# A change to a kernel

A Trainium2 kernel in raw Bass. Each change is traced through the code before it is run; then its result is given, and at the end why.

## The inputs

From the reference program:

~~~python
kernel_name = 'mk_perceiver_d1_seqx_r2_a5fb83'
~~~

The reference program's inputs, by name, type and shape:

~~~text
x: float32 [1, 256, 1024]
ctx_2048: float32 [1, 25088, 1024]
mask_BxS2_bk0: bool [1, 25088]
L0_attn_Wqa: float32 [1024, 256]
L0_attn_Wqb: float32 [256, 3072]
L0_attn_Wkva: float32 [1024, 320]
L0_attn_Wkvb: float32 [256, 4096]
L0_attn_Wout: float32 [2048, 1024]
L0_ffn_gate_w: float32 [1024, 8]
L0_ffn_w1: float32 [8, 1024, 4096]
L0_ffn_b1: float32 [8, 4096]
L0_ffn_w2: float32 [8, 4096, 1024]
L0_ffn_b2: float32 [8, 1024]
L0_ffn_wd: float32 [8, 1024, 32]
L0_ffn_wu: float32 [8, 32, 1024]
L0_ffn_sw1: float32 [1024, 4096]
L0_ffn_sb1: float32 [4096]
L0_ffn_sw2: float32 [4096, 1024]
L0_ffn_sb2: float32 [1024]
L0_ffn_swd: float32 [1024, 32]
L0_ffn_swu: float32 [32, 1024]
~~~

## The kernel

This version passes the check below. Parts that the changes do not touch are left out, as marked.

~~~python
from contextlib import ExitStack
import concourse.bass as bass
from concourse import mybir
F32 = mybir.dt.float32
F32R = mybir.dt.float32r
BF16 = mybir.dt.bfloat16
I32 = mybir.dt.int32
U32 = mybir.dt.uint32
U8 = mybir.dt.uint8
ALU = mybir.AluOpType
ACT = mybir.ActivationFunctionType
X = mybir.AxisListType.X
P = 128
D = 1024
TOK = 256
NT = TOK // P
NC = D // P
HALF = 512
KEYS = 25088
NBLK = KEYS // HALF
KJ = HALF // P
NLIST = 56
H = 16
NOPE = 128
ROPE = 64
QH = NOPE + ROPE
RANK = 256
NR = RANK // P
E = 8
TOPK = 2
CAP = int(TOK * 1.25 / E)
SLOTS = TOPK * CAP
F = 4096
NF = F // P
AR = 32
TILE = 4096
HT = TILE // 2
STEPS = F // HALF
RAW = 6
SPLIT = 3
ROUND = [("s1", 0), ("w1", 0)] + [x for k in range(1, STEPS) for x in (("w1", k), ("w2", k - 1))]\
    + [("s2", 0), ("w2", STEPS - 1)]
NHALF = 2 * len(ROUND)
assert NHALF % RAW == 0 and NHALF % SPLIT == 0
FIRST_HALF = {tile: 2 * n for n, tile in enumerate(ROUND)}
COMBINE = 9
COMB_BANKS = (4, 3, 7, 2)
TURN = 3
S_BANKS = (5, 6, 7, 0)
NEG = -1e30
SCALE = QH ** -0.5
EPS = 1e-5
C_ID, C_UP, C_CAUS = 0, 128, 256
C_COS, C_SIN = 384, 448
C_I8, C_I40, C_BNO = 512, 520, 560
NCONST = 560 + NBLK
def build(nc, x, ctx, mask, Wqa, Wqb, Wkva, Wkvb, Wout, gate_w, w1, b1, w2, b2, wd, wu,
          sw1, sb1, sw2, sb2, swd, swu, consts, out):
    with ExitStack() as stack:
        def sb(name, shape, dt=F32):
            return stack.enter_context(nc.sbuf_tensor(name, shape, dt))
        def sem(name):
            return stack.enter_context(nc.semaphore(name))
        x_sb = sb("x_sb", [P, NT, D])
# ... lines 65 to 91 left out
        slot_w = sb("slot_w", [SLOTS, E])
        slot_w_e = sb("slot_w_e", [SLOTS, 1])
# ... lines 94 to 123 left out
        def sb_early(name, shape, dt=F32):
            return early.enter_context(nc.sbuf_tensor(name, shape, dt))
# ... lines 126 to 128 left out
        h = projecting.enter_context(nc.sbuf_tensor("h", [P, 2 * NT * D], F32))
        hN = h[:, 0:NT * D].rearrange("p (t d) -> p t d", t=NT)
        hT = h[:, NT * D:2 * NT * D].rearrange("p (c t) -> p c t", c=NC)
        def part_of(memory):
            def part(at, shape, rows=P):
                n = 1
                for s in shape:
                    n *= s
                v = memory[0:rows, at:at + n]
                if len(shape) == 2:
                    return v.rearrange("p (a b) -> p a b", a=shape[0])
                if len(shape) == 3:
                    return v.rearrange("p (a b c) -> p a b c", a=shape[0], b=shape[1])
                return v
            return part
        part = part_of(arena)
# ... lines 145 to 169 left out
        projecting.close()
        attn_s = [sb_early(f"attn_{n}", [P, 2, TOK], F32R) for n in ("hi", "lo")]
        wout_s = [sb_early(f"wout_{n}", [P, 2, D], F32R) for n in ("hi", "lo")]
        early.close()
        hT_s = [sb(f"hT_{n}", [P, NC, TOK], F32R) for n in ("hi", "lo")]
        w_s = [sb(f"w_{n}", [P, SPLIT, HT], F32R) for n in ("hi", "lo")]
        raw = sb("raw", [P, RAW, HT])
        sel = sb("sel", [P, NT, E * SLOTS])
        xs_s = [sb(f"xs_{n}", [P, NC, SLOTS], F32R) for n in ("hi", "lo")]
        hid_s = [sb(f"hid_{n}", [P, 2, 4, SLOTS], F32R) for n in ("hi", "lo")]
        shid_s = [sb(f"shid_{n}", [P, 4, TOK], F32R) for n in ("hi", "lo")]
        y_s = [sb(f"y_{n}", [SLOTS, 2, HALF], F32R) for n in ("hi", "lo")]
        ct_e = sb("ct_e", [SLOTS, TOK], F32R)
        late = sb("late", [P, 8464])
        late_part = part_of(late)
        fN = late_part(0, [NT, D])
        a_sb = late_part(6992, [HALF], rows=SLOTS)
        fT = late_part(2048, [NC, TOK])
        combT = late_part(2048, [E, TOK], rows=SLOTS)
        selw = late_part(4096, [NT, E * SLOTS])
        shid = late_part(4096, [4, TOK])
        xs = late_part(7824, [NC, SLOTS])
        hid = late_part(7504, [4, SLOTS])
        wd_sb = late_part(5376, [NC, AR])
        wub_sb = late_part(5632, [2, HALF], rows=AR + 1)
        ga = late_part(6656, [SLOTS], rows=AR + 1)
        gs = late_part(6736, [TOK], rows=AR + 1)
        ps = stack.enter_context(nc.psum_tensor("ps", [P, 8, HALF], F32))
        consts_in, x_in, mask_in, small_in = sem("consts_in"), sem("x_in"), sem("mask_in"), sem("small_in")
        dve_chain = sem("dve_chain")
        ones_set, constb_set = sem("ones_set"), sem("constb_set")
        any_ready, any_ps, list_ready = sem("any_ready"), sem("any_ps"), sem("list_ready")
        b1_ps, b1T_ready = sem("b1_ps"), sem("b1T_ready")
        ln_var_ready = [sem(f"ln_var_ready{n}") for n in range(3)]
        ln_sd_ready = [sem(f"ln_sd_ready{n}") for n in range(3)]
        ln_h_ready = [sem(f"ln_h_ready{n}") for n in range(3)]
        lnT_ps = [sem(f"lnT_ps{n}") for n in range(3)]
# ... lines 207 to 231 left out
        wout_used = sem("wout_used")
        x2_ready = sem("x2_ready")
        gate_ps, g_neg_ready, g_exp_ready = sem("gate_ps"), sem("g_neg_ready"), sem("g_exp_ready")
        onehot_ready, pos_ps, sel_ready = sem("onehot_ready"), sem("pos_ps"), sem("sel_ready")
        combT_ps, combT_ready = sem("combT_ps"), sem("combT_ready")
        gate_in, swd_used = sem("gate_in"), sem("swd_used")
        norm_hi, norm_lo = sem("norm_hi"), sem("norm_lo")
        raw_in = [sem(f"raw_in{s}") for s in range(RAW)]
        w_hi_done, w_lo_done, w_used = sem("w_hi_done"), sem("w_lo_done"), sem("w_used")
        wd_in, wub_in = sem("wd_in"), sem("wub_in")
        gather_ps, xs_hi_done, xs_ready = sem("gather_ps"), sem("xs_hi_done"), sem("xs_ready")
        adapt_ps, ga_ready, gs_ready = sem("adapt_ps"), sem("ga_ready"), sem("gs_ready")
        a_copied, a_turned = sem("a_copied"), sem("a_turned")
        gelu_done, b1e_ready = sem("gelu_done"), sem("b1e_ready")
        hid_hi_done, hid_ready = sem("hid_hi_done"), sem("hid_ready")
        sgelu_done, shid_hi_done, shid_ready = sem("sgelu_done"), sem("shid_hi_done"), sem("shid_ready")
        slot_w_ps, y_hi_done = sem("slot_w_ps"), sem("y_hi_done")
        y_ps, y_ready, ct_ready = sem("y_ps"), sem("y_ready"), sem("ct_ready")
        comb_ps, comb_added, sh_added = sem("comb_ps"), sem("comb_added"), sem("sh_added")
        sh_ps, out_ready, out_stored = sem("sh_ps"), sem("out_ready"), sem("out_stored")
        ctx_v = ctx.rearrange("(b p j) d -> b p j d", p=P, j=KJ)
        mask_rows_v = mask.rearrange("(b n) -> b n", n=HALF)
        out_v = out.rearrange("a (t p) d -> p (a t) d", p=P)
        def half_source(e, n):
            (kind, k), x = ROUND[n // 2], n % 2
            if kind == "w1":
                return w1[bass.ds(e, 1)].rearrange("a (c p) f -> p (a c) f", p=P)[:, 4 * x:4 * x + 4, k * HALF:(k + 1) * HALF]
            if kind == "w2":
                return w2[bass.ds(e, 1)].rearrange("a (k x j p) d -> k x p (a j) d", x=2, j=2, p=P)[k, x]
            if kind == "s1":
                return sw1.rearrange("(c p) (s x f) -> s x p c f", p=P, s=STEPS, x=2)[bass.ds(e, 1), x]\
                    .rearrange("a p c f -> (a p) c f")
            return sw2.rearrange("(s x j p) d -> s x p j d", x=2, j=2, p=P)[bass.ds(e, 1), x].rearrange("a p j d -> (a p) j d")
        def half_view(v, n):
            return v.rearrange("p (c f) -> p c f", c={"w1": 4, "w2": 2, "s1": 8, "s2": 2}[ROUND[n // 2][0]])
        out_sb = late_part(4096, [NT, D])
        block = stack.enter_context(nc.Block())
        @block.sync
        def _(sp):
            sp.dma_start(mask_blocks[:, :], mask_rows_v[1:1 + NBLK, :]).then_inc(mask_in, 16)
            sp.dma_start(cst[:, :], consts).then_inc(consts_in, 16)
            sp.dma_start(x_sb[:, :, :], x.rearrange("a (t p) d -> p (a t) d", p=P)).then_inc(x_in, 16)
            sp.dma_start(b1_raw[:, 0:2, :], b1.rearrange("e (f q) -> (e f) q", q=P).rearrange("(a r) q -> r a q", r=P))\
                .then_inc(small_in, 16)
# ... lines 276 to 293 left out
            for s in range(4):
                sp.dma_start(wout_sb[:, 4 * s:4 * s + 4, :],
                             Wout[s * HALF:(s + 1) * HALF, :].rearrange("(h p) n -> p h n", p=P)).then_inc(wout_in[s], 16)
            sp.wait_ge(qk_ps, H)
            for n in range(RAW):
                sp.dma_start(half_view(raw[:, n, :], n), half_source(0, n)).then_inc(raw_in[n], 16)
            sp.wait_ge(x2_ready, NT * 2)
            sp.dma_start(wd_sb, swd.rearrange("(c p) r -> p c r", p=P)).then_inc(wd_in, 16)
            sp.dma_start(wub_sb[0:AR].rearrange("p a b -> p (a b)"), wu[0]).then_inc(wub_in, 16)
            sp.dma_start(wub_sb[AR:AR + 1].rearrange("p a b -> p (a b)"), b2[0:1, :]).then_inc(wub_in, 16)
            sp.wait_ge(adapt_ps, 1)
            sp.dma_start(wd_sb, wd[0].rearrange("(c p) r -> p c r", p=P)).then_inc(wd_in, 16)
            def load(e, n, source_e, m):
                sp.wait_ge(w_lo_done, NHALF * e + n + 1)
                sp.dma_start(half_view(raw[:, m % RAW, :], m), half_source(source_e, m)).then_inc(raw_in[m % RAW], 16)
            with sp.Fori(0, E - 1) as e:
                for n in range(NHALF):
                    if n + RAW < NHALF:
                        load(e, n, e, n + RAW)
                    else:
                        load(e, n, e + 1, n + RAW - NHALF)
                    if n == 10:
                        sp.wait_ge(adapt_ps, e + 2)
                        sp.dma_start(wd_sb, wd[bass.ds(e + 1, 1)].rearrange("a (c p) r -> p (a c) r", p=P)).then_inc(wd_in, 16)
                sp.wait_ge(y_ps, e + 2)
                sp.dma_start(wub_sb[0:AR].rearrange("p a b -> p (a b)"),
                             wu[bass.ds(e + 1, 1)].rearrange("a r d -> (a r) d")).then_inc(wub_in, 16)
                sp.dma_start(wub_sb[AR:AR + 1].rearrange("p a b -> p (a b)"), b2[bass.ds(e + 1, 1), :])\
                    .then_inc(wub_in, 16)
            for n in range(NHALF - RAW):
                load(E - 1, n, E - 1, n + RAW)
            sp.wait_ge(y_ps, E + 1)
            sp.dma_start(wub_sb[0:AR].rearrange("p a b -> p (a b)"), swu).then_inc(wub_in, 16)
            sp.dma_start(wub_sb[AR:AR + 1].rearrange("p a b -> p (a b)"), sb2.rearrange("(a d) -> a d", a=1))\
                .then_inc(wub_in, 16)
            for t in range(NT):
                for a in range(2):
                    sp.wait_ge(out_ready, 2 * t + a + 1)
                    sp.dma_start(out_v[:, t, a * HALF:(a + 1) * HALF], out_sb[:, t, a * HALF:(a + 1) * HALF])\
                        .then_inc(out_stored, 16)
            sp.wait_ge(out_stored, 16 * NT * 2)
        @block.scalar
        def _(act):
            def layernorm_sd(n):
                act.wait_ge(ln_var_ready[n], 1)
                nc.scalar.activation(ln_sd[:, :], ln_var[:, :], ACT.Sqrt).then_inc(ln_sd_ready[n], 1)
            def layernorm_drain(n, scale, hT=hT):
                for t in range(NT):
                    act.wait_ge(lnT_ps[n], 2 * t + 1)
                    nc.scalar.activation(hT[:, 0:4, t * P:(t + 1) * P], ps[:, 2 * t, :].rearrange("p (c q) -> p c q", c=4),
                                         ACT.Copy, scale=scale).then_inc(lnT_act[n], 1)
# ... lines 345 to 351 left out
            with act.Fori(0, pairs) as i:
# ... lines 353 to 356 left out
                for q in range(NT):
# ... lines 358 to 361 left out
                    act.wait_ge(t_filled[0], 10 * i + 8 + q + 1)
                    nc.scalar.activation(probT[:, q, 0:HALF], ps[:, 4, :], ACT.Copy).then_inc(t_drained[0], 1)
            layernorm_sd(1)
            layernorm_drain(1, 1.0)
            act.wait_ge(proj_ps, 1)
            nc.scalar.activation(qaT, ps[:, 4, :].rearrange("p (k t) -> p k t", k=NR), ACT.Copy).then_inc(qaT_ready, 1)
            def queries_turned(t):
                act.wait_ge(qpeT_ps, t + 1)
                nc.scalar.activation(q_peT[:, :, t * P:(t + 1) * P],
                                     ps[:, 2 * t:2 * t + 2, :].rearrange("p b (h q) -> p (b h) q", h=4), ACT.Copy)\
                    .then_inc(qpeT_ready, 1)
# ... lines 373 to 403 left out
            def gathered_hi(count):
                act.wait_ge(gather_ps, count)
                nc.scalar.activation(xs_s[0][:, :, :].rearrange("p (a c) s -> p a (c s)", a=2), ps[:, 0:2, 0:4 * SLOTS],
                                     ACT.Copy).then_inc(xs_hi_done, 1)
                nc.scalar.activation(xs.rearrange("p (a c) s -> p a (c s)", a=2), ps[:, 0:2, 0:4 * SLOTS], ACT.Copy)\
                    .then_inc(xs_hi_done, 1)
            def weigh_hi(count):
                act.wait_ge(y_ps, count)
                act.wait_ge(ct_ready, count)
                nc.scalar.activation(y_s[0][:, :, :], ps[0:SLOTS, 3:5, :], ACT.Copy, scale=slot_w_e[:, 0:1]).then_inc(y_hi_done, 1)
            def half(e, n):
                at = NHALF * e + n
                act.wait_ge(raw_in[n % RAW], 16 * (NHALF // RAW * e + n // RAW + 1))
                act.wait_ge(w_used, at + 1)
                nc.scalar.activation(w_s[0][:, n % SPLIT, :], raw[:, n % RAW, :], ACT.Copy).then_inc(w_hi_done, 1)
                if n == 3:
                    act.wait_ge(w_used, NHALF * e + 2 + SPLIT)
                    act.wait_ge(b1e_ready, e + 1)
                    for j in range(4):
                        last = nc.scalar.activation(shid[:, j, :], ps[:, 5 + j // 2, (j % 2) * TOK:(j % 2 + 1) * TOK],
                                                    ACT.Gelu, bias=b1_e[:, NF + j:NF + j + 1])
                    last.then_inc(sgelu_done, 1)
                if n == 4:
                    act.wait_ge(adapt_ps, e + 2)
                    nc.scalar.activation(ga[0:AR, :], ps[0:AR, 7, 0:SLOTS], ACT.Gelu).then_inc(ga_ready, 1)
                if n == 5:
                    act.wait_ge(sgelu_done, e + 1)
                    nc.scalar.activation(shid_s[0][:, :, :], shid, ACT.Copy).then_inc(shid_hi_done, 1)
                for k in range(STEPS):
                    first = FIRST_HALF["w1", k]
                    if n == first + 3:
                        act.wait_ge(w_used, NHALF * e + first + 2 + SPLIT)
                        nc.scalar.activation(a_sb, ps[0:SLOTS, k % 2, :], ACT.Copy).then_inc(a_copied, 1)
                    if n == first + 4:
                        act.wait_ge(a_turned, STEPS * e + k + 1)
                        for j in range(4):
                            last = nc.scalar.activation(hid[:, j, :], ps[:, 2, j * SLOTS:(j + 1) * SLOTS], ACT.Gelu,
                                                        bias=b1_e[:, 4 * k + j:4 * k + j + 1])
                        last.then_inc(gelu_done, 1)
# ... lines 443 to 446 left out
            for t in range(NT):
                nc.scalar.activation(hT_s[0][:, :, t * P:(t + 1) * P], fT[:, :, t * P:(t + 1) * P], ACT.Copy)\
                    .then_inc(norm_hi, 1)
            act.sem_inc(gelu_done, 1)
            half(0, 0)
            half(0, 1)
            act.wait_ge(g_neg_ready, 1)
            for t in range(NT):
                nc.scalar.activation(g_exp[:, t, :], ps[:, 4, t * E:(t + 1) * E], ACT.Exp, bias=g_neg[:, t:t + 1],
                                     accum_out=g_sum[:, t:t + 1]).then_inc(g_exp_ready, 1)
            act.wait_ge(adapt_ps, 1)
            nc.scalar.activation(gs[0:AR, :], ps[0:AR, 7, 0:TOK], ACT.Gelu).then_inc(gs_ready, 1)
            gathered_hi(1)
            act.wait_ge(norm_lo, NT)
            for n in range(4):
                bank = COMB_BANKS[n]
                act.wait_ge(combT_ps, n + 1)
                nc.scalar.activation(combT[:, 2 * n:2 * n + 2, :],
                                     ps[0:SLOTS, bank, :].rearrange("p (e t) -> p e t", e=2), ACT.Copy).then_inc(combT_ready, 1)
            weigh_hi(1)
            with act.Fori(0, E - 1) as e:
                for n in range(2, NHALF):
                    half(e, n)
                for n in range(2):
                    half(e + 1, n)
                weigh_hi(e + 2)
                gathered_hi(e + 2)
            for n in range(2, NHALF):
                half(E - 1, n)
            weigh_hi(E + 1)
        @block.vector
        def _(dve):
            chain = [0]
            def link(ins):
                chain[0] += 1
                ins.then_inc(dve_chain, 1)
                dve.wait_ge(dve_chain, chain[0])
            def layernorm(n, hN=hN):
                for t in range(NT):
                    for a in range(2):
                        last = nc.vector.bn_stats(ln_st[:, t, a, :], x_sb[:, t, a * HALF:(a + 1) * HALF])
                link(last)
                for t in range(NT):
                    last = nc.vector.bn_aggr(ln_mv[:, t, :], ln_st[:, t, :, :].rearrange("p a s -> p (a s)"))
                link(last)
                nc.vector.tensor_scalar(ln_var[:, :], ln_mv[:, :, 1], EPS, None, ALU.add).then_inc(ln_var_ready[n], 1)
                dve.wait_ge(ln_sd_ready[n], 1)
                link(nc.vector.reciprocal(ln_rs[:, :], ln_sd[:, :]))
                for t in range(NT):
                    nc.vector.tensor_scalar(hN[:, t, :], x_sb[:, t, :], ln_mv[:, t, 0:1], ln_rs[:, t:t + 1],
                                            ALU.subtract, ALU.mult).then_inc(ln_h_ready[n], 1)
            def layernorm_drain(n, scale, hT=hT):
                for t in range(NT):
                    dve.wait_ge(lnT_ps[n], 2 * t + 2)
                    nc.vector.tensor_scalar(hT[:, 4:8, t * P:(t + 1) * P],
                                            ps[:, 2 * t + 1, :].rearrange("p (c q) -> p c q", c=4),
                                            scale, None, ALU.mult).then_inc(lnT_dve[n], 1)
            nc.vector.memset(onesf[:, :], 1.0).then_inc(ones_set, 1)
            nc.vector.memset(onesb[:, :], 1.0).then_inc(ones_set, 1)
# ... lines 506 to 533 left out
            with dve.Fori(0, pairs) as i:
                for b in range(2):
                    dve.wait_ge(mrow_in[b], 16 * i + 16)
                    nc.vector.tensor_scalar(bias_row[0:1, b, :].rearrange("o (j p) -> o j p", j=KJ),
                                            mask_row[0:1, b, :].rearrange("o (p j) -> o j p", j=KJ),
                                            -NEG, NEG, ALU.mult, ALU.add).then_inc(bias_ready, 1)
                for b in range(2):
                    for c in range(1, NC, 2):
# ... lines 542 to 556 left out
                for q in range(NT):
                    dve.wait_ge(t_filled[1], 10 * i + 8 + q + 1)
                    nc.vector.tensor_copy(probT[:, q, HALF:2 * HALF], ps[:, 5, :]).then_inc(t_drained[1], 1)
                for q in range(NT):
                    one = slice(q, q + 1)
# ... lines 562 to 568 left out
                    nc.vector.scalar_tensor_tensor(out=acc, in0=acc, scalar=alpha[:, one], in1=ps[:, bank:bank + 2, :],
                                                   op0=ALU.mult, op1=ALU.add).then_inc(o_added[q], 1)
            for q in range(NT):
                dve.wait_ge(o_added[q], pairs + 1)
# ... lines 573 to 582 left out
            def rotate(out_even, out_odd, even, odd, cosv, sinv, shape):
                n = shape[0] * shape[1]
                tmp = [rope_tmp[:, k, 0:n].rearrange("p (a b) -> p a b", a=shape[0]) for k in range(4)]
                nc.vector.tensor_tensor(tmp[0], even, cosv, ALU.mult)
                nc.vector.tensor_tensor(tmp[1], odd, sinv, ALU.mult)
                nc.vector.tensor_tensor(tmp[2], even, sinv, ALU.mult)
                link(nc.vector.tensor_tensor(tmp[3], odd, cosv, ALU.mult))
                nc.vector.tensor_tensor(out_even, tmp[0], tmp[1], ALU.subtract)
                return nc.vector.tensor_tensor(out_odd, tmp[2], tmp[3], ALU.add)
# ... lines 592 to 609 left out
            for s in range(H + 4):
                if 0 <= s - 1 < H:
# ... lines 612 to 620 left out
                    nc.vector.tensor_scalar(p_sb[:, g % 2, 1:3, :], p_sb[:, g % 2, 1:3, :], s_inv[:, g % 2, 1:2], None,
                                            ALU.mult).then_inc(hp_ready, 1)
                if 0 <= s - 2 < H:
                    g = s - 2
# ... lines 625 to 642 left out
            def gathered_lo(count):
                dve.wait_ge(xs_hi_done, 2 * count)
                nc.vector.tensor_tensor(xs_s[1][:, :, :].rearrange("p (a c) s -> p a (c s)", a=2), ps[:, 0:2, 0:4 * SLOTS],
                                        xs_s[0][:, :, :].bitcast(F32).rearrange("p (a c) s -> p a (c s)", a=2), ALU.subtract)\
                    .then_inc(xs_ready, 1)
            def weigh_lo(count):
                dve.wait_ge(y_hi_done, count)
                nc.vector.scalar_tensor_tensor(out=y_s[1][:, :, :], in0=ps[0:SLOTS, 3:5, :], scalar=slot_w_e[:, 0:1],
                                               in1=y_s[0][:, :, :].bitcast(F32), op0=ALU.mult, op1=ALU.subtract).then_inc(y_ready, 1)
            def add_expert(e, rows):
                for r in rows:
                    dve.wait_ge(comb_ps, 4 * e + r + 1)
                    to = x_sb[:, r // 2, (r % 2) * HALF:(r % 2 + 1) * HALF]
                    nc.vector.tensor_tensor(to, to, ps[:, (5, 6, 7, 5)[r], :], ALU.add).then_inc(comb_added, 1)
            def half(e, n):
                at = NHALF * e + n
                dve.wait_ge(w_hi_done, at + 1)
                nc.vector.tensor_tensor(w_s[1][:, n % SPLIT, :], raw[:, n % RAW, :], w_s[0][:, n % SPLIT, :].bitcast(F32),
                                        ALU.subtract).then_inc(w_lo_done, 1)
                if n == 0:
                    dve.wait_ge(gelu_done, STEPS * e + 1)
                    nc.vector.tensor_copy(b1_e[:, 0:NF], b1T[:, bass.ds(e * NF, NF)])
                    nc.vector.tensor_copy(b1_e[:, NF:NF + 4], b1T[:, bass.ds(e * 4 + E * NF, 4)]).then_inc(b1e_ready, 1)
                for k in range(STEPS):
                    if n == FIRST_HALF["w1", k] + 4:
                        dve.wait_ge(gelu_done, STEPS * e + k + 2)
                        nc.vector.tensor_copy(hid_s[0][:, k % 2, :, :], hid).then_inc(hid_hi_done, 1)
                        dve.wait_ge(hid_hi_done, STEPS * e + k + 1)
                        nc.vector.tensor_tensor(hid_s[1][:, k % 2, :, :], hid, hid_s[0][:, k % 2, :, :].bitcast(F32),
                                                ALU.subtract).then_inc(hid_ready, 1)
                if n in (7, 9):
                    dve.wait_ge(shid_hi_done, e + 1)
                    two = slice(n - 7, n - 5)
                    nc.vector.tensor_tensor(shid_s[1][:, two, :], shid[:, two, :], shid_s[0][:, two, :].bitcast(F32),
                                            ALU.subtract).then_inc(shid_ready, 1)
                if n == COMBINE + 2:
                    add_expert(e, (0, 1, 2))
                if n == COMBINE + 5:
                    add_expert(e, (3,))
                    nc.vector.tensor_copy(slot_w_e[:, :], slot_w[:, bass.ds(e, 1)])
                    nc.vector.tensor_copy(ct_e[:, :], combT[:, bass.ds(e, 1), :].rearrange("p a t -> p (a t)"))\
                        .then_inc(ct_ready, 1)
            def add_shared(e):
                dve.wait_ge(w_used, NHALF * e + FIRST_HALF["s2", 0] + 2 + SPLIT)
                for r in range(2 * NT):
                    to = x_sb[:, r // 2, (r % 2) * HALF:(r % 2 + 1) * HALF]
                    nc.vector.scalar_tensor_tensor(out=to, in0=ps[:, S_BANKS[r], :], scalar=0.2, in1=to,
                                                   op0=ALU.mult, op1=ALU.add).then_inc(sh_added, 1)
            layernorm(2, fN)
            nc.vector.memset(ga[AR:AR + 1, :], 1.0)
            nc.vector.memset(gs[AR:AR + 1, :], 1.0)
            nc.vector.memset(ct_e[:, :].bitcast(F32), 0.0)
            nc.vector.memset(slot_w_e[:, :], 0.0)
            layernorm_drain(2, 1.0, fT)
            dve.wait_ge(norm_hi, NT)
            for t in range(NT):
                at = (slice(None), slice(None), slice(t * P, (t + 1) * P))
                nc.vector.tensor_tensor(hT_s[1][at], fT[at], hT_s[0][at].bitcast(F32), ALU.subtract).then_inc(norm_lo, 1)
            dve.wait_ge(b1T_ready, 1)
            half(0, 0)
            dve.wait_ge(gate_ps, 1)
            link(nc.vector.tensor_reduce(g_max[:, :], ps[:, 4, 0:NT * E].rearrange("p (t e) -> p t e", t=NT), X, ALU.max))
            nc.vector.tensor_scalar(g_neg[:, :], g_max[:, :], -1.0, None, ALU.mult).then_inc(g_neg_ready, 1)
            dve.wait_ge(g_exp_ready, NT)
            link(nc.vector.reciprocal(g_inv[:, :], g_sum[:, :]))
            for t in range(NT):
                last = nc.vector.tensor_scalar(probs[:, t, :], g_exp[:, t, :], g_inv[:, t:t + 1], None, ALU.mult)
# ... lines 710 to 713 left out
            for t in range(NT):
                last = nc.vector.max_index(top_i[:, t, :], top_v[:, t, :], probs[:, t, :])
            link(last)
            link(nc.vector.tensor_copy(top_f[:, :, :], top_i[:, :, :]))
            for t in range(NT):
                for k in range(TOPK):
                    last = nc.vector.tensor_scalar(onehot[:, t, :, k], cst[:, C_I8:C_I8 + E], top_f[:, t, k:k + 1], None,
                                                   ALU.is_equal)
            link(last)
            flat = onehot[:, :, :, :].rearrange("p t e k -> p t (e k)")
            nc.vector.tensor_copy(onehotb[:, :, :], flat).then_inc(onehot_ready, 1)
            link(nc.vector.tensor_scalar(far[:, :, :], flat, -1000.0, 1000.0, ALU.mult, ALU.add))
            half(0, 1)
            dve.wait_ge(pos_ps, 1)
            link(nc.vector.tensor_tensor(slot[:, :, :], far[:, :, :],
                                         ps[:, 2, 0:NT * E * TOPK].rearrange("p (t n) -> p t n", t=NT), ALU.add))
            for t in range(NT):
                last = nc.vector.tensor_tensor(sel[:, t, :].rearrange("p (n s) -> p n s", s=CAP),
                                               cst[:, C_I40:C_I40 + CAP].unsqueeze(1).broadcast_to([P, E * TOPK, CAP]),
                                               slot[:, t, :].unsqueeze(2).broadcast_to([P, E * TOPK, CAP]), ALU.is_equal)
            link(last)
            for t in range(NT):
                for k in range(TOPK):
                    one = [v.rearrange("p (e k s) -> p e k s", e=E, k=TOPK)[:, :, k, :]
                           for v in (sel[:, t, :], selw[:, t, :])]
                    nc.vector.tensor_scalar(one[1], one[0], top_v[:, t, k:k + 1], None, ALU.mult).then_inc(sel_ready, 1)
            gathered_lo(1)
            dve.wait_ge(combT_ready, 4)
            dve.wait_ge(slot_w_ps, 1)
            link(nc.vector.tensor_copy(slot_w[:, :], ps[0:SLOTS, 4, 0:E]))
            nc.vector.memset(ps[0:SLOTS, 3:5, :], 0.0).then_inc(y_ps, 1)
            dve.sem_inc(ct_ready, 1)
            dve.sem_inc(sh_added, 1)
            weigh_lo(1)
            with dve.Fori(0, E - 1) as e:
                for n in range(2, NHALF):
                    half(e, n)
                add_shared(e)
                for n in range(2):
                    half(e + 1, n)
                weigh_lo(e + 2)
                gathered_lo(e + 2)
            for n in range(2, NHALF):
                half(E - 1, n)
            add_shared(E - 1)
            weigh_lo(E + 1)
            add_expert(E, range(2 * NT))
            dve.wait_ge(comb_added, 4 * E + 4)
            for r in range(2 * NT):
                t, a = r // 2, r % 2
                dve.wait_ge(sh_ps, r + 1)
                nc.vector.scalar_tensor_tensor(out=out_sb[:, t, a * HALF:(a + 1) * HALF], in0=ps[:, S_BANKS[r], :], scalar=0.2,
                                               in1=x_sb[:, t, a * HALF:(a + 1) * HALF], op0=ALU.mult, op1=ALU.add)\
                    .then_inc(out_ready, 1)
        @block.tensor
        def _(pe):
            mm, turn = nc.tensor.matmul, nc.tensor.transpose
            def layernorm_turn(n, hN=hN):
                for t in range(NT):
                    pe.wait_ge(ln_h_ready[n], t + 1)
                    for a in range(2):
                        for c in range(4):
                            cc = 4 * a + c
                            last = turn(ps[:, 2 * t + a, c * P:(c + 1) * P], hN[:, t, cc * P:(cc + 1) * P], ident)
                        last.then_inc(lnT_ps[n], 1)
                pe.wait_ge(lnT_act[n], NT)
                pe.wait_ge(lnT_dve[n], NT)
# ... lines 781 to 784 left out
            mm(ps[0:1, 6, 0:NBLK], any_blk[:, :], cst[0:NBLK, C_BNO:C_BNO + NBLK], start=True, stop=True)
            mm(ps[:, 6, 64:65], onesf[0:NBLK, :], any_blk[:, :], start=True, stop=True).then_inc(any_ps, 1)
            layernorm_turn(0)
            pe.wait_ge(small_in, 32)
# ... lines 789 to 795 left out
                def turn_keys(b, c):
                    if c == 0:
                        pe.wait_ge(ctx_in[b], 16 * i + 16)
                    pe.wait_ge(t_drained[c % 2], 10 * i + 4 * b + c // 2 + 1)
                    for j in range(KJ):
                        last = turn(ps[:, 4 + c % 2, j * P:(j + 1) * P], ctx_t[b][:, j, c * P:(c + 1) * P], ident)
                    last.then_inc(t_filled[c % 2], 1)
                def score(b, c):
                    pe.wait_ge(t_drained[c % 2], 10 * i + 4 * b + c // 2 + 2)
                    for q in range(NT):
                        mm(ps[:, 2 * q + b, :], hT[:, c, q * P:(q + 1) * P], kT[b][:, c, :], start=(c == 0), stop=False)
# ... lines 807 to 864 left out
            def turn_queries(t):
                pe.wait_ge(q_rot_ready, 2 * t + 2)
                for m in range(H // 2):
                    last = turn(ps[:, 2 * t + m // 4, (m % 4) * P:(m % 4 + 1) * P],
                                q_rot[:, 2 * m:2 * m + 2, :].rearrange("p h n -> p (h n)"), ident)
                last.then_inc(qpeT_ps, 1)
# ... lines 871 to 886 left out
            def head_project(g):
                if g >= 1:
                    pe.wait_ge(qk_ready, g)
                for k in range(NR):
                    mm(ps[:, 4, 0:TOK], wqb_sb[:, k, g, 0:NOPE], qaT[:, k, :], start=(k == 0), stop=(k == NR - 1))
                for k in range(NR):
                    last = mm(ps[:, 4, TOK:2 * TOK], wkvb_sb[:, k, g, 0:NOPE], compT[:, k, :],
                              start=(k == 0), stop=(k == NR - 1))
                last.then_inc(qk_ps, 1)
            def head_scores(g):
                pe.wait_ge(qk_ready, g + 1)
                if g >= 1:
                    pe.wait_ge(hexp_ready, g)
                r = slice(ROPE * (g % 2), ROPE * (g % 2) + ROPE)
                for t in range(NT):
                    to, keys = ps[:, 5, t * P:(2 * t + 1) * P], (t + 1) * P
                    mm(to, qkT[:, g % 2, t * P:(t + 1) * P], qkT[:, g % 2, TOK:TOK + keys], start=True, stop=False)
                    mm(to, q_peT[r, g // 2, t * P:(t + 1) * P], k_peT[r, 0:keys], start=False, stop=False)
                    last = mm(ps[:, 5, 2 * t * P:(2 * t + 1) * P], identb[:, :], causalb[:, :], start=False, stop=True)
                last.then_inc(hs_ps, 1)
            def head_turn(g):
                pe.wait_ge(hp_ready, g + 1)
                if g >= 1:
                    pe.wait_ge(pT_ready, g)
                for m in range(3):
                    last = turn(ps[:, 6, m * P:(m + 1) * P], p_sb[:, g % 2, m, :], ident)
                last.then_inc(pT_ps, 1)
            def head_values(g):
                pe.wait_ge(pT_ready, g + 1)
                if g >= 1:
                    pe.wait_ge(ho_ready, g)
                mm(ps[:, 7, 0:TOK], v_sb[:, 0, g, :], pT_sb[:, g % 2, 0:2, :].rearrange("p a k -> p (a k)"), start=True, stop=False)
                mm(ps[:, 7, P:TOK], v_sb[:, 1, g, :], pT_sb[:, g % 2, 2, :], start=False, stop=True).then_inc(ho_ps, 1)
            def head_out(g):
                pe.wait_ge(ho_ready, g + 1)
                pe.wait_ge(wout_lo_done, g + 1)
                for t in range(NT):
                    for part, wpart in ((0, 0), (1, 0), (0, 1)):
                        for a in range(2):
                            last = mm(ps[:, 2 * t + a, :], attn_s[part][:, g % 2, t * P:(t + 1) * P],
                                      wout_s[wpart][:, g % 2, a * HALF:(a + 1) * HALF],
                                      start=(g == 0 and part == 0 and wpart == 0), stop=(g == H - 1 and wpart == 1))
                last.then_inc(wout_used, 1)
            for s in range(H + 4):
# ... lines 931 to 934 left out
                for lag, stage in enumerate((head_project, head_scores, head_turn, head_values, head_out)):
                    if 0 <= s - lag < H:
                        stage(s - lag)
            pe.sem_inc(w_used, SPLIT)
            def gather(e):
                for c in range(NC):
                    for t in range(NT):
                        last = mm(ps[:, c // 4, (c % 4) * SLOTS:(c % 4 + 1) * SLOTS], fN[:, t, c * P:(c + 1) * P],
                                  sel[:, t, bass.ds(e * SLOTS, SLOTS)], start=(t == 0), stop=(t == NT - 1))
                last.then_inc(gather_ps, 1)
            def combine(e, rows):
                pe.wait_ge(y_ready, e + 1)
                pe.wait_ge(ct_ready, e + 1)
                for r in rows:
                    if r == 3:
                        pe.wait_ge(comb_added, 4 * e + 1)
                    for part in range(2):
                        last = mm(ps[:, (5, 6, 7, 5)[r], :], ct_e[:, (r // 2) * P:(r // 2 + 1) * P], y_s[part][:, r % 2, :],
                                  start=(part == 0), stop=(part == 1))
                    last.then_inc(comb_ps, 1)
            def adapter(e):
                pe.wait_ge(xs_ready, e + 1)
                pe.wait_ge(wd_in, 16 * e + 32)
                for c in range(NC):
                    last = mm(ps[0:AR, 7, 0:SLOTS], wd_sb[:, c, :], xs[:, c, :], start=(c == 0), stop=(c == NC - 1))
                last.then_inc(adapt_ps, 1)
            def half(e, n):
                (kind, k), x = ROUND[n // 2], n % 2
                hi, lo = (half_view(w[:, n % SPLIT, :], n) for w in w_s)
                if kind == "w2" and x == 0:
                    pe.wait_ge(hid_ready, STEPS * e + k + 1)
                if kind == "s2" and x == 0:
                    pe.wait_ge(shid_ready, 2 * e + 2)
                if kind == "w2" and k == 0 and x == 0:
                    pe.wait_ge(y_ready, e + 1)
                pe.wait_ge(w_lo_done, NHALF * e + n + 1)
                if kind == "w1":
                    to = ps[0:SLOTS, k % 2, :]
# ... lines 973 to 977 left out
                elif kind == "w2":
                    for j in range(2):
                        for part in range(2):
                            for a in range(2):
                                mm(ps[0:SLOTS, 3 + a, :], hid_s[part][:, k % 2, 2 * x + j, :], hi[:, j, a * HALF:(a + 1) * HALF],
                                   start=(k == 0 and x == 0 and j == 0 and part == 0), stop=False)
                    for j in range(2):
                        for a in range(2):
                            last = mm(ps[0:SLOTS, 3 + a, :], hid_s[0][:, k % 2, 2 * x + j, :], lo[:, j, a * HALF:(a + 1) * HALF],
                                      start=False, stop=False)
                elif kind == "s1":
                    for j in range(2):
                        for c in range(NC):
                            for w, act_part in ((hi, 0), (hi, 1), (lo, 0)):
                                last = mm(ps[:, 5 + x, j * TOK:(j + 1) * TOK], w[:, c, j * P:(j + 1) * P],
                                          hT_s[act_part][:, c, :], start=(c == 0 and act_part == 0 and w is hi),
                                          stop=(c == NC - 1 and w is lo))
                else:
                    for w, parts in ((hi, (0, 1)), (lo, (0,))):
                        for j in range(2):
                            for part in parts:
                                for r in range(2 * NT):
                                    last = mm(ps[:, S_BANKS[r], :], shid_s[part][:, 2 * x + j, (r // 2) * P:(r // 2 + 1) * P],
                                              w[:, j, (r % 2) * HALF:(r % 2 + 1) * HALF],
                                              start=(x == 0 and j == 0 and part == 0 and w is hi), stop=(x == 1 and j == 1 and w is lo))
                last.then_inc(w_used, 1)
                for q in range(STEPS):
                    if n == FIRST_HALF["w1", q] + 2:
                        pe.wait_ge(a_copied, STEPS * e + q + 1)
                        for j in range(4):
                            last = turn(ps[:, 2, j * SLOTS:(j + 1) * SLOTS], a_sb[:, j * P:(j + 1) * P], ident[0:SLOTS, 0:SLOTS])
                        last.then_inc(a_turned, 1)
                if n == COMBINE:
                    pe.wait_ge(ga_ready, e + 1)
                    pe.wait_ge(sgelu_done, e + 1)
                    combine(e, (0, 1, 2))
                if n == COMBINE + 3:
                    combine(e, (3,))
                if n == FIRST_HALF["s2", 0] - 1:
                    pe.wait_ge(comb_added, 4 * e + 4)
                if n == FIRST_HALF["w2", STEPS - 1] + 1:
                    pe.wait_ge(wub_in, 32 * e + 32)
                    for a in range(2):
                        last = mm(ps[0:SLOTS, 3 + a, :], ga, wub_sb[:, a, :], start=False, stop=True)
                    last.then_inc(y_ps, 1)
            layernorm_turn(2, fN)
            pe.wait_ge(gate_in, 16)
# ... lines 1025 to 1028 left out
            last.then_inc(gate_ps, 1)
            pe.wait_ge(wd_in, 16)
            for c in range(NC):
                last = mm(ps[0:AR, 7, 0:TOK], wd_sb[:, c, :], fT[:, c, :], start=(c == 0), stop=(c == NC - 1))
# ... lines 1033 to 1038 left out
            mm(ps[:, 2, n:2 * n], onesb[:, :], onehotb[:, 0, :], start=True, stop=False)
            mm(ps[:, 2, n:2 * n], upperb[:, :], onehotb[:, 1, :], start=False, stop=True).then_inc(pos_ps, 1)
            half(0, 1)
            pe.wait_ge(sel_ready, NT * TOPK)
# ... lines 1043 to 1052 left out
            for e in range(E):
                for t in range(NT):
                    last = mm(ps[0:SLOTS, 4, e:e + 1], selw[:, t, e * SLOTS:(e + 1) * SLOTS], onesf[:, 0:1],
                              start=(t == 0), stop=(t == NT - 1))
            last.then_inc(slot_w_ps, 1)
            pe.wait_ge(combT_ready, 4)
            adapter(0)
            with pe.Fori(0, E - 1) as e:
                for n in range(2, NHALF):
                    half(e, n)
                pe.wait_ge(sh_added, 4 * e + 5)
                gather(e + 1)
                for n in range(2):
                    half(e + 1, n)
                adapter(e + 1)
            for n in range(2, NHALF):
                half(E - 1, n)
            pe.wait_ge(sh_added, 4 * E + 1)
            combine(E, range(2 * NT))
            pe.wait_ge(wub_in, 32 * E + 32)
            pe.wait_ge(comb_added, 4 * E + 4)
            for r in range(2 * NT):
                mm(ps[:, S_BANKS[r], :], gs[:, (r // 2) * P:(r // 2 + 1) * P], wub_sb[:, r % 2, :], start=True, stop=True)\
                    .then_inc(sh_ps, 1)
_INS = ['x', 'ctx_2048', 'mask', 'L0_attn_Wqa', 'L0_attn_Wqb', 'L0_attn_Wkva', 'L0_attn_Wkvb', 'L0_attn_Wout',
        'L0_ffn_gate_w', 'L0_ffn_w1', 'L0_ffn_b1', 'L0_ffn_w2', 'L0_ffn_b2', 'L0_ffn_wd', 'L0_ffn_wu', 'L0_ffn_sw1',
        'L0_ffn_sb1', 'L0_ffn_sw2', 'L0_ffn_sb2', 'L0_ffn_swd', 'L0_ffn_swu', 'consts']
_OUTS = [((1, TOK, D), 'float32')]
def constants(np):
    c = np.zeros((P, NCONST), np.float32)
    c[:, C_ID:C_ID + P] = np.eye(P)
    c[:, C_UP:C_UP + P] = np.triu(np.ones((P, P)), 1)
    c[:, C_CAUS:C_CAUS + P] = np.triu(np.full((P, P), NEG), 1)
# ... lines 1086 to 1094 left out
def kernel(**inputs):
# ... lines 1096 to 1105 left out
    for name in _INS:
        a = _np.ascontiguousarray(given[name])
        arrays[f"in_{name}_dram"] = a
        args.append(nc.dram_tensor(f"in_{name}_dram", a.shape, _mybir.dt.from_np(a.dtype), kind="ExternalInput").ap())
    for i, (shape, dtype) in enumerate(_OUTS):
        dt = _mybir.dt.from_np(_np.dtype(dtype))
        args.append(nc.dram_tensor(f"out_{i}_dram", shape, dt, kind="ExternalOutput").ap())
# ... lines 1113 to 1117 left out
~~~

## The check

Each version is built for the chip and then run in the instruction-level simulator with its race detector on. The run must end, and the outputs must be finite and agree with the reference within bounds. A version can fail by a data race, a semaphore race, a deadlock, NaN or inf, wrong values, a read of memory that it has not written, or a refusal by the build. The simulator fills memory that was never written with NaN and refuses most reads of bytes that still belong to an earlier tile. The race detector takes semaphore waits and drains, with what follows from them, as order. Queue order serves between TensorE's matmuls and transposes, except in the row-tile case below; on another engine it does not order a compute instruction's write after an earlier compute instruction's read, whatever the distance. It also counts as data races, when nothing orders them, two engines on one PSUM bank and 32-partition quadrant, reads included; two matmuls from different row tiles of one tiling mode into one bank and quadrant; and two Pool instructions in which different Q7 cores both read or both write the same 16 partitions, the cores being counted from each operand's start partition. A wait on an engine's compute instruction covers its earlier compute instructions. Most reads of SBUF or PSUM bytes last written under another tensor's name are refused, padding included.

## Change 1, to the kernel above

~~~diff
--- before.py
+++ after.py
@@ -180,7 +180,7 @@
         shid_s = [sb(f"shid_{n}", [P, 4, TOK], F32R) for n in ("hi", "lo")]
         y_s = [sb(f"y_{n}", [SLOTS, 2, HALF], F32R) for n in ("hi", "lo")]
         ct_e = sb("ct_e", [SLOTS, TOK], F32R)
-        late = sb("late", [P, 8464])
+        late = sb("late", [P, 9488])
         late_part = part_of(late)
         fN = late_part(0, [NT, D])
         a_sb = late_part(6992, [HALF], rows=SLOTS)
@@ -194,6 +194,7 @@
         wub_sb = late_part(5632, [2, HALF], rows=AR + 1)
         ga = late_part(6656, [SLOTS], rows=AR + 1)
         gs = late_part(6736, [TOK], rows=AR + 1)
+        swub_sb = late_part(8464, [2, HALF], rows=AR + 1)
         ps = stack.enter_context(nc.psum_tensor("ps", [P, 8, HALF], F32))
         consts_in, x_in, mask_in, small_in = sem("consts_in"), sem("x_in"), sem("mask_in"), sem("small_in")
         dve_chain = sem("dve_chain")
@@ -238,7 +239,7 @@
         norm_hi, norm_lo = sem("norm_hi"), sem("norm_lo")
         raw_in = [sem(f"raw_in{s}") for s in range(RAW)]
         w_hi_done, w_lo_done, w_used = sem("w_hi_done"), sem("w_lo_done"), sem("w_used")
-        wd_in, wub_in = sem("wd_in"), sem("wub_in")
+        wd_in, wub_in, swub_in = sem("wd_in"), sem("wub_in"), sem("swub_in")
         gather_ps, xs_hi_done, xs_ready = sem("gather_ps"), sem("xs_hi_done"), sem("xs_ready")
         adapt_ps, ga_ready, gs_ready = sem("adapt_ps"), sem("ga_ready"), sem("gs_ready")
         a_copied, a_turned = sem("a_copied"), sem("a_turned")
@@ -248,7 +249,7 @@
         slot_w_ps, y_hi_done = sem("slot_w_ps"), sem("y_hi_done")
         y_ps, y_ready, ct_ready = sem("y_ps"), sem("y_ready"), sem("ct_ready")
         comb_ps, comb_added, sh_added = sem("comb_ps"), sem("comb_added"), sem("sh_added")
-        sh_ps, out_ready, out_stored = sem("sh_ps"), sem("out_ready"), sem("out_stored")
+        out_ready, out_stored = sem("out_ready"), sem("out_stored")
         ctx_v = ctx.rearrange("(b p j) d -> b p j d", p=P, j=KJ)
         mask_rows_v = mask.rearrange("(b n) -> b n", n=HALF)
         out_v = out.rearrange("a (t p) d -> p (a t) d", p=P)
@@ -301,6 +302,9 @@
             sp.dma_start(wd_sb, swd.rearrange("(c p) r -> p c r", p=P)).then_inc(wd_in, 16)
             sp.dma_start(wub_sb[0:AR].rearrange("p a b -> p (a b)"), wu[0]).then_inc(wub_in, 16)
             sp.dma_start(wub_sb[AR:AR + 1].rearrange("p a b -> p (a b)"), b2[0:1, :]).then_inc(wub_in, 16)
+            sp.dma_start(swub_sb[0:AR].rearrange("p a b -> p (a b)"), swu).then_inc(swub_in, 16)
+            sp.dma_start(swub_sb[AR:AR + 1].rearrange("p a b -> p (a b)"), sb2.rearrange("(a d) -> a d", a=1))\
+                .then_inc(swub_in, 16)
             sp.wait_ge(adapt_ps, 1)
             sp.dma_start(wd_sb, wd[0].rearrange("(c p) r -> p c r", p=P)).then_inc(wd_in, 16)
             def load(e, n, source_e, m):
@@ -322,10 +326,6 @@
                     .then_inc(wub_in, 16)
             for n in range(NHALF - RAW):
                 load(E - 1, n, E - 1, n + RAW)
-            sp.wait_ge(y_ps, E + 1)
-            sp.dma_start(wub_sb[0:AR].rearrange("p a b -> p (a b)"), swu).then_inc(wub_in, 16)
-            sp.dma_start(wub_sb[AR:AR + 1].rearrange("p a b -> p (a b)"), sb2.rearrange("(a d) -> a d", a=1))\
-                .then_inc(wub_in, 16)
             for t in range(NT):
                 for a in range(2):
                     sp.wait_ge(out_ready, 2 * t + a + 1)
@@ -456,6 +456,7 @@
                                      accum_out=g_sum[:, t:t + 1]).then_inc(g_exp_ready, 1)
             act.wait_ge(adapt_ps, 1)
             nc.scalar.activation(gs[0:AR, :], ps[0:AR, 7, 0:TOK], ACT.Gelu).then_inc(gs_ready, 1)
+            half(0, 2)
             gathered_hi(1)
             act.wait_ge(norm_lo, NT)
             for n in range(4):
@@ -463,15 +464,14 @@
                 act.wait_ge(combT_ps, n + 1)
                 nc.scalar.activation(combT[:, 2 * n:2 * n + 2, :],
                                      ps[0:SLOTS, bank, :].rearrange("p (e t) -> p e t", e=2), ACT.Copy).then_inc(combT_ready, 1)
-            weigh_hi(1)
             with act.Fori(0, E - 1) as e:
-                for n in range(2, NHALF):
+                for n in range(SPLIT, NHALF):
                     half(e, n)
-                for n in range(2):
+                for n in range(SPLIT):
                     half(e + 1, n)
                 weigh_hi(e + 2)
                 gathered_hi(e + 2)
-            for n in range(2, NHALF):
+            for n in range(SPLIT, NHALF):
                 half(E - 1, n)
             weigh_hi(E + 1)
         @block.vector
@@ -692,7 +692,8 @@
             nc.vector.memset(ga[AR:AR + 1, :], 1.0)
             nc.vector.memset(gs[AR:AR + 1, :], 1.0)
             nc.vector.memset(ct_e[:, :].bitcast(F32), 0.0)
-            nc.vector.memset(slot_w_e[:, :], 0.0)
+            for y in y_s:
+                nc.vector.memset(y[:, :, :].bitcast(F32), 0.0)
             layernorm_drain(2, 1.0, fT)
             dve.wait_ge(norm_hi, NT)
             for t in range(NT):
@@ -724,6 +725,7 @@
             nc.vector.tensor_copy(onehotb[:, :, :], flat).then_inc(onehot_ready, 1)
             link(nc.vector.tensor_scalar(far[:, :, :], flat, -1000.0, 1000.0, ALU.mult, ALU.add))
             half(0, 1)
+            half(0, 2)
             dve.wait_ge(pos_ps, 1)
             link(nc.vector.tensor_tensor(slot[:, :, :], far[:, :, :],
                                          ps[:, 2, 0:NT * E * TOPK].rearrange("p (t n) -> p t n", t=NT), ALU.add))
@@ -740,31 +742,28 @@
             gathered_lo(1)
             dve.wait_ge(combT_ready, 4)
             dve.wait_ge(slot_w_ps, 1)
-            link(nc.vector.tensor_copy(slot_w[:, :], ps[0:SLOTS, 4, 0:E]))
-            nc.vector.memset(ps[0:SLOTS, 3:5, :], 0.0).then_inc(y_ps, 1)
+            nc.vector.tensor_copy(slot_w[:, :], ps[0:SLOTS, 4, 0:E])
+            for s in (y_ps, y_hi_done, y_ready):
+                dve.sem_inc(s, 1)
             dve.sem_inc(ct_ready, 1)
             dve.sem_inc(sh_added, 1)
-            weigh_lo(1)
             with dve.Fori(0, E - 1) as e:
-                for n in range(2, NHALF):
+                for n in range(SPLIT, NHALF):
                     half(e, n)
                 add_shared(e)
-                for n in range(2):
+                for n in range(SPLIT):
                     half(e + 1, n)
                 weigh_lo(e + 2)
                 gathered_lo(e + 2)
-            for n in range(2, NHALF):
+            for n in range(SPLIT, NHALF):
                 half(E - 1, n)
             add_shared(E - 1)
             weigh_lo(E + 1)
-            add_expert(E, range(2 * NT))
-            dve.wait_ge(comb_added, 4 * E + 4)
             for r in range(2 * NT):
                 t, a = r // 2, r % 2
-                dve.wait_ge(sh_ps, r + 1)
-                nc.vector.scalar_tensor_tensor(out=out_sb[:, t, a * HALF:(a + 1) * HALF], in0=ps[:, S_BANKS[r], :], scalar=0.2,
-                                               in1=x_sb[:, t, a * HALF:(a + 1) * HALF], op0=ALU.mult, op1=ALU.add)\
-                    .then_inc(out_ready, 1)
+                dve.wait_ge(comb_ps, 4 * E + r + 1)
+                nc.vector.tensor_tensor(out_sb[:, t, a * HALF:(a + 1) * HALF], x_sb[:, t, a * HALF:(a + 1) * HALF],
+                                        ps[:, S_BANKS[r], :], ALU.add).then_inc(out_ready, 1)
         @block.tensor
         def _(pe):
             mm, turn = nc.tensor.matmul, nc.tensor.transpose
@@ -942,14 +941,14 @@
                         last = mm(ps[:, c // 4, (c % 4) * SLOTS:(c % 4 + 1) * SLOTS], fN[:, t, c * P:(c + 1) * P],
                                   sel[:, t, bass.ds(e * SLOTS, SLOTS)], start=(t == 0), stop=(t == NT - 1))
                 last.then_inc(gather_ps, 1)
-            def combine(e, rows):
+            def combine(e, rows, banks=(5, 6, 7, 5)):
                 pe.wait_ge(y_ready, e + 1)
                 pe.wait_ge(ct_ready, e + 1)
                 for r in rows:
-                    if r == 3:
+                    if banks[r] in banks[:r]:
                         pe.wait_ge(comb_added, 4 * e + 1)
                     for part in range(2):
-                        last = mm(ps[:, (5, 6, 7, 5)[r], :], ct_e[:, (r // 2) * P:(r // 2 + 1) * P], y_s[part][:, r % 2, :],
+                        last = mm(ps[:, banks[r], :], ct_e[:, (r // 2) * P:(r // 2 + 1) * P], y_s[part][:, r % 2, :],
                                   start=(part == 0), stop=(part == 1))
                     last.then_inc(comb_ps, 1)
             def adapter(e):
@@ -993,13 +992,20 @@
                                           hT_s[act_part][:, c, :], start=(c == 0 and act_part == 0 and w is hi),
                                           stop=(c == NC - 1 and w is lo))
                 else:
+                    last_round = isinstance(e, int) and e == E - 1
+                    if last_round and x == 0:
+                        pe.wait_ge(swub_in, 32)
+                        for r in range(2 * NT):
+                            mm(ps[:, S_BANKS[r], :], gs[:, (r // 2) * P:(r // 2 + 1) * P], swub_sb[:, r % 2, :],
+                               start=True, stop=False)
                     for w, parts in ((hi, (0, 1)), (lo, (0,))):
                         for j in range(2):
                             for part in parts:
                                 for r in range(2 * NT):
+                                    first = x == 0 and j == 0 and part == 0 and w is hi
                                     last = mm(ps[:, S_BANKS[r], :], shid_s[part][:, 2 * x + j, (r // 2) * P:(r // 2 + 1) * P],
                                               w[:, j, (r % 2) * HALF:(r % 2 + 1) * HALF],
-                                              start=(x == 0 and j == 0 and part == 0 and w is hi), stop=(x == 1 and j == 1 and w is lo))
+                                              start=first and not last_round, stop=(x == 1 and j == 1 and w is lo))
                 last.then_inc(w_used, 1)
                 for q in range(STEPS):
                     if n == FIRST_HALF["w1", q] + 2:
@@ -1068,12 +1074,7 @@
             for n in range(2, NHALF):
                 half(E - 1, n)
             pe.wait_ge(sh_added, 4 * E + 1)
-            combine(E, range(2 * NT))
-            pe.wait_ge(wub_in, 32 * E + 32)
-            pe.wait_ge(comb_added, 4 * E + 4)
-            for r in range(2 * NT):
-                mm(ps[:, S_BANKS[r], :], gs[:, (r // 2) * P:(r // 2 + 1) * P], wub_sb[:, r % 2, :], start=True, stop=True)\
-                    .then_inc(sh_ps, 1)
+            combine(E, range(2 * NT), S_BANKS)
 _INS = ['x', 'ctx_2048', 'mask', 'L0_attn_Wqa', 'L0_attn_Wqb', 'L0_attn_Wkva', 'L0_attn_Wkvb', 'L0_attn_Wout',
         'L0_ffn_gate_w', 'L0_ffn_w1', 'L0_ffn_b1', 'L0_ffn_w2', 'L0_ffn_b2', 'L0_ffn_wd', 'L0_ffn_wu', 'L0_ffn_sw1',
         'L0_ffn_sb1', 'L0_ffn_sw2', 'L0_ffn_sb2', 'L0_ffn_swd', 'L0_ffn_swu', 'consts']
~~~

### Trace

**Step 1. Diff, in order.**
- `late` grows from 8464 to 9488 words. `swub_sb` takes words 8464 to 9488 on 33 rows.
- `swub_in` replaces `sh_ps`.
- SP loads `swu` and `sb2` early into `swub_sb`. The tail load into `wub_sb` and its `y_ps` wait go.
- ACT: `half(0, 2)` moves before `gathered_hi(1)`, `weigh_hi(1)` goes, and loops split at SPLIT = 3.
- DVE: `y_s` is zeroed and the `slot_w_e` memset goes. `half(0, 2)` moves early. The PSUM 3:5 memset and `weigh_lo(1)` become three `sem_inc`s, and the `slot_w` copy loses `link`. The tail becomes one add per quarter, gated by `comb_ps`.
- PE: `combine` takes banks. The last s2 tile starts with `gs` x `swub_sb` in banks 5, 6, 7, 0. The tail is `combine(E, ..., S_BANKS)`.

**Step 2. Constants.** STEPS = 8, ROUND has 18 tiles, NHALF = 36, SLOTS = 80. First halves: s1 0, w1[0] 2, w1[k] 4k, w2[k] 4k+6 (k=7: 34), s2 32.

**Step 3. New space and bytes.** 8464 + 2·512 = 9488, which fits the enlarged tensor. The growth is 4096 B. The late-phase tensors printed from `hT_s` to `late` come to 147456 + 37952 = 185408 B, and `x_sb` adds 8192, giving 193600 B against about 212992 usable. The small tensors are in lines left out, so the total cannot be closed. `late` is allocated last, so `raw`, `w_s` and `y_s` keep their addresses.

Can the DMA into the new words meet an old user? SP waits `x2_ready >= 4` first. That follows the attention output, for which PE had consumed the attention operands. The exact aliases are in omitted lines. The two DMAs add 32 in total and PE waits for 32, so no partial count suffices.

**Step 4. Early `half(0, 2)`.** ACT needs `raw_in[2] >= 16` and `w_used >= 3`. The second is met by `pe.sem_inc(w_used, SPLIT)`. No side branch fires at n = 2 on ACT or DVE. DVE runs it after `onehot_ready`. ACT reaches it after `g_neg_ready` and `adapt_ps >= 1`, neither of which needs DVE beyond that point. There is no cycle visible.

PE's `half(0, 2)` writes bank 0, which holds gather output. Does `w_lo_done >= 3` now come too soon? `adapter(0)` precedes it on PE and waits `xs_ready >= 1`, set by DVE's read in `gathered_lo(1)`, itself behind both ACT reads. Closed.

**Step 5. Loop trips.** ACT `half(e+1, 2)` waits `w_used >= 36(e+1)+3`. After the initial 3 that means `half(e, 35)` is finished. For e = 0 this is 39, for e = 3 it is 147, for e = 6 it is 255. PE's `half(e, 35)` needs its `w_lo_done`, issued earlier, and no `weigh` or `gather` of the next round. The raw slot 2 load follows `w_lo_done >= 36e+33`. `gathered_hi(e+2)` comes after on ACT, while PE's `half(e+1, 2)` stands behind `adapter(e+1)`. No engine waits in a circle. The w slot 2 overwrite is ordered by the same `w_used`.

**Step 6. Zeroed `y_s`.** `sem_inc(y_ready, 1)` by itself is no completion signal for the memsets. Who orders them for `combine(0)`? They precede `layernorm_drain(2)`, whose increments PE awaits as `lnT_dve[2] >= 2`. Covered. The memsets come after DVE's wait on `ln_sd_ready[2]` and its links, which cover earlier ACT and DVE work. Both `y_s` and `ct_e` are zero, so the dummy combine adds finite zero. `slot_w_e` is first written at `half(0, 14)`, before `weigh_hi(2)`.

**Step 7. Unlinked `slot_w` copy.** The Trainium skill's VectorE page says DRAIN does not make a same-engine read after write safe. The reader is the copy at n = 14. Before it, DVE at n = 6 awaits `hid_hi_done`, raised by a DVE instruction after the `slot_w` copy. That wait covers it. The bank 4 read must also precede PE's write at n = 6. PE waits `w_lo_done >= 4` at half 3, signalled by DVE after the copy. Closed, although `y_ready` alone would not do it.

**Step 8. Seeded semaphores.** `y_ps`: DVE 1, then PE. PE's first increment at n = 35 follows its `y_ready >= 1` wait, and DVE increments `y_ps` before `y_ready`. `y_hi_done`: ACT's first increment follows `y_ps >= 2`, hence DVE's seed. `y_ready` finishes at 1 + 8 = 9, which `combine(8)` awaits. `ct_ready` also reaches 9. Each target has only one meeting order.

**Step 9. Adapter inside s2.** `half(E - 1, n)` in the final unrolled loop has integer 7, so n = 32 takes the branch once. The register `e` inside `Fori` gives False. The operands are `gs` [33,128] and `swub_sb` [33,512], both SBUF from partition 0, with output one full bank. `start=True` clears each bank over all four quadrants, and each of the 512 columns is written. The following matmuls use `start=False`, so they accumulate. The PSUM page's has_written rule supports this.

Are the banks free? After n = 31 PE waited `comb_added >= 32`, freeing 5, 6 and 7. Bank 0 was last read by ACT for k = 6, awaited as `a_copied` at n = 26. `gs` was written by ACT before `combT_ready`, which PE awaited 4 of. Words 6736 to 6992 are not reused. K = 33 and K = 128 in one group resembles the existing `ga` term, but here PE issues full-height matmuls after the small one. They are not different row tiles of one mode.

Values: formerly x + 0.2·shared, then 0.2·adapter. Now it is 0.2·(adapter + shared). The bias row with 1.0 is kept.

**Step 10. Tail.** PE waits `sh_added >= 33`: 1 + 4·8 = 33. Then `combine(8)` writes banks 5, 6, 7, 0, no bank repeats, and so no `comb_added` wait is needed. DVE waits `comb_ps >= 33 + r`. Rounds 0 to 7 gave 32, and the tail gives 33 to 36. The read of `x_sb` after `add_shared` on the same engine is ordered through `sh_added` to PE and back by `comb_ps`. The add has one PSUM input, which is legal.

`out_sb` covers words 4096 to 6144, over `shid`, `wd_sb` and part of `wub_sb`. PE's last reads of `wd_sb` and `wub_sb` precede `combine(8)`, and `comb_ps` covers them. `wub_in` ends at 32 + 7·32 = 256, awaited at half 35, so no DMA is pending. SP stores still follow `out_ready` 1 to 4.

**Step 11. Weighing.** No fault has been found. The riskiest new access is the unsynchronised `slot_w` copy with its bank 4 read. `w_lo_done` at PE's half 3 and `dve.wait_ge(hid_hi_done, ...)` close it. What remains open is the omitted allocation list and the bytes beneath the grown `late`. The forecast is a pass.

Verdict before the run: it passes the check (chance of passing: 85 in 100).

### Result

The version failed with a data race.

~~~text
RaceCondition: Single-core race (core 0)
WRITE(late) without proper synchronization with prior op READ(late) which is PE instruction #879, but this WRITE is only synchronized with PE instructions through #878.
Prior Instruction I-3492 :  PE Matmult wait:S[combT_ready]>=1 out=[dt.float32@ps_set+2048:[[4096, 80], [1, 1]]] in=[dt.float32@onesf_set:[[128, 128], [1, 1]], dt.float32@late_set+4096:[[9488, 128], [1, 80]]] start_tensor_calc=True stop_tensor_calc=False tile_size=(128, 128) tile_position=(0, 0) 
Current Instruction I-870 : ACT Activation wait:S[b1e_ready]>=R[Activation_tmp_867] out=[dt.float32@late_set+4096:[[9488, 128], [1, 256]]] in=[dt.float32@ps_set+2560:[[4096, 128], [1, 256]], dt.float32@b1_e_set+32:[[36, 128], [1, 1]], 1, 0] func=ActivationFunctionType.Gelu 
~~~

## Why change 1 failed

Another version passed the same check. Against the failing version:

~~~diff
--- before.py
+++ after.py
@@ -464,6 +464,7 @@
                 act.wait_ge(combT_ps, n + 1)
                 nc.scalar.activation(combT[:, 2 * n:2 * n + 2, :],
                                      ps[0:SLOTS, bank, :].rearrange("p (e t) -> p e t", e=2), ACT.Copy).then_inc(combT_ready, 1)
+            act.wait_ge(slot_w_ps, 1)
             with act.Fori(0, E - 1) as e:
                 for n in range(SPLIT, NHALF):
                     half(e, n)
~~~

The message reports ACT's Gelu writing `shid` (words 4096 to 5120 of `late`) over `selw` (words 4096 to 5376) while PE's `slot_w` matmuls may still read it. PE issues those 16 matmuls, ending in `last.then_inc(slot_w_ps, 1)`, after the `combT_ps` group and after `half(0, 1)`.

ACT's Gelu at n = 3 waits `w_used >= 2 + SPLIT` = 5. That is PE's initial 3 plus halves 0 and 1, all before the `slot_w` matmuls. `b1e_ready >= 1` comes from DVE's `half(0, 0)`, and `combT_ps >= 4` stops just before them. So ACT is ordered through #878 and not #879, the first of them.

In the passing kernel `weigh_hi(1)` waited `y_ps >= 1`. DVE raised it only after `dve.wait_ge(slot_w_ps, 1)`. The change deleted `weigh_hi(1)` and with it ACT's only path to `slot_w_ps` before the first Gelu into `shid`.

The repair's `act.wait_ge(slot_w_ps, 1)` before the loop restores the order. The increment sits on the last matmul, so it cures the race. The rule is the check's: only semaphore waits and drains order engines. The Trainium skill's architecture overview calls unsynchronised access to one memory a real hazard, so a chip could compute wrong slot weights, depending on timing (not run).

The trace in hindsight. No step visited the waits lost with `weigh_hi(1)`. Step 1 lists "`weigh_hi(1)` goes", and step 5 tests the split loops only for cycles and for reuse of w and raw slots, closing with "ordered by the same `w_used`". Step 7 checks the `slot_w` copy's bank 4 read on DVE and PE, but not PE's reads of `selw`.

No step asked whether ACT's first `n == 3` branch still stood behind the routing phase. The printed code shows that it does not, and that this matters: `selw = late_part(4096, ...)` and `shid = late_part(4096, ...)` share words. The Gelu's thresholds, `w_used >= 5` and `b1e_ready >= 1`, are both met by work earlier than the `slot_w` matmuls. Step 10 named `shid` as sharing words with `out_sb`, yet never asked who last read those words before round 0.

Step 11 therefore ranked the wrong access as riskiest; the `slot_w` copy is ordered as step 7 says.

To carry over. When a removed call contained waits, list for that engine what each wait covered transitively, then check its next writes to aliased views of one buffer against the other engines' last reads there.
